# A change to a kernel

A Trainium2 kernel in raw Bass. Each change is traced through the code before it is run; then its result is given, and at the end why.

## The inputs

From the reference program:

~~~python
kernel_name = 'mk_gnn_resnorm_d2_gnn_r8_156d92'
~~~

The reference program's inputs, by name, type and shape:

~~~text
x: float32 [6250, 128]
src: int32 [106250]
dst: int32 [106250]
L0_gnn_W_in: float32 [128, 256]
L0_gnn_b_in: float32 [256]
L0_gnn_router_W: float32 [3, 512, 8]
L0_gnn_router_b: float32 [3, 8]
L0_gnn_weak_W: float32 [3, 4, 256, 256]
L0_gnn_weak_b: float32 [3, 4, 256]
L0_gnn_strong_W1: float32 [3, 4, 256, 512]
L0_gnn_strong_b1: float32 [3, 4, 512]
L0_gnn_strong_W2: float32 [3, 4, 512, 256]
L0_gnn_strong_b2: float32 [3, 4, 256]
L0_gnn_conf_W: float32 [3, 256, 1]
L0_gnn_conf_b: float32 [3, 1]
L0_gnn_W_out: float32 [256, 128]
L0_gnn_b_out: float32 [128]
L1_gnn_W1: float32 [128, 128]
L1_gnn_a_src1: float32 [4, 32]
L1_gnn_a_dst1: float32 [4, 32]
L1_gnn_b1: float32 [128]
L1_gnn_W2: float32 [128, 128]
L1_gnn_a_src2: float32 [1, 128]
L1_gnn_a_dst2: float32 [1, 128]
L1_gnn_b2: float32 [128]
~~~

## The kernel

This version passes the check below. Parts that the changes do not touch are left out, as marked.

~~~python
import concourse.bass as bass
from concourse import mybir
from contextlib import ExitStack
F32 = mybir.dt.float32
BF16 = mybir.dt.bfloat16
I32 = mybir.dt.int32
U32 = mybir.dt.uint32
ALU = mybir.AluOpType
ACT = mybir.ActivationFunctionType
AX = mybir.AxisListType
P = 128
N = 6250
E = 106250
GROUPS = -(-N // P)
NP = GROUPS * P
ET = 832
EP = ET * P
DUMMY = NP
IN, H, LAYERS = 128, 256, 3
LOOPS = 3750
NW, NS = 4, 4
# ... lines 22 to 25 left out
SLOTS = 4
RING = 32
UNITS = RING // SLOTS
# ... lines 29 to 31 left out
RUN = 64
COLS = GROUPS * RUN + RUN
SMAX = E + GROUPS * LEAST + 2 * RING
CAP = SMAX + RUN
STRIDE = 12
BATCH = 4
# ... lines 38 to 44 stand in the diff
EPS_LN = 1e-5
EPS_GAT = 1e-16
def w(eng, sem, value):
    if not (isinstance(value, int) and value <= 0):
        eng.wait_ge(sem, value)
def gnn_kernel(nc, x, src, dst, W_in, b_in, router_W, router_b, weak_W, weak_b, strong_W1, strong_b1,
# ... lines 51 to 53 left out
    with ctx:
        def sb(name, shape, dt=F32):
            return ctx.enter_context(nc.sbuf_tensor(name, shape, dt))
        def sem(name):
            return ctx.enter_context(nc.semaphore(name))
        def dram(name, shape, dt=F32):
            return nc.dram_tensor(name, shape, dt, kind="Internal").ap()
        hidden_tab = [dram(f"hidden_tab{i}", [NP + 1, H]) for i in range(LAYERS)]
# ... lines 62 to 64 left out
        PART_ROWS = (0, 32, 64)
        h_res = sb("h_res", [P, GROUPS, H])
        x_res = sb("x_res", [P, GROUPS, IN])
# ... lines 68 to 72 left out
        ring = sb("ring", [P, RING, H])
# ... lines 74 to 77 left out
        cum_full = sb("cum_full", [1, GROUPS + 1], I32)
        most_i = sb("most_i", [1, 1], I32)
        before_cut = sb("before_cut", [P, GROUPS + 1, SLOTS])
        gcut = sb("gcut", [P, GROUPS + 1])
        ad = [sb(f"ad{i}", [P, GROUPS, HEADS]) for i in range(2)]
# ... lines 83 to 91 stand in the diff
        w2_w = wbuf[:, 6144:10240].rearrange("p (c s n) -> p c s n", c=4, s=NS)
        from_cut = wbuf[:, GROUPS * GW:GROUPS * GW + GROUPS * GSLOTS].rearrange("p (g s) -> p g s", s=GSLOTS)
        to_cut = wbuf[:, GROUPS * (GW + GSLOTS):GROUPS * (GW + 2 * GSLOTS)].rearrange("p (g s) -> p g s", s=GSLOTS)
        gat_rows = h_res[:, :, 0:GW]
        iota = sb("iota", [P, P])
        iota_b = sb("iota_b", [P, P], BF16)
        ident = sb("ident", [P, P])
# ... lines 99 to 108 stand in the diff
        bucket = sb("bucket", [P, GROUPS], BF16)
        bkt_first = sb("bkt_first", [P, 1])
        zeros = wbuf[:, z_at + 3 * P:z_at + 4 * P]
        rank = sb("rank", [P, GROUPS])
# ... lines 113 to 133 left out
        wk_parts = sb("wk_parts", [P, LAYERS, NW * H], BF16)
# ... lines 135 to 146 left out
        part = sb("part", [P, H])
        agg_flat = agg_team_t[:].rearrange("p k n -> p (k n)")
        strong = [sb(f"strong{i}", [P, 4, TEAM * P]) for i in range(2)]
        weak = [sb(f"weak{i}", [P, NW, H]) for i in range(2)]
        scaled_d = sb("scaled_d", [P, TEAM, H])
        scaled = [scaled_a, scaled_b, scaled_c, scaled_d]
        from_cur = sb("from_cur", [P, SLOTS])
        prep_room = weak[1][:].rearrange("p e n -> p (e n)")
        iota_i = prep_room[:, 0:P].bitcast(I32)
# ... lines 156 to 173 stand in the diff
        y, y_neg, y_exp = (room[1][:, i * P:(i + 1) * P] for i in range(3))
        logit_t = sb("logit_t", [NE + 1, TEAM * P])
        logit = sb("logit", [P, TEAM, NE + 1])
        top = sb("top", [P, TEAM, 8])
# ... lines 178 to 184 left out
        x1 = [agg_flat[:, i * IN:(i + 1) * IN] for i in range(2)]
        x1_t = [agg_flat[:, (2 + i) * IN:(3 + i) * IN] for i in range(2)]
# ... lines 187 to 199 left out
        ps_w1 = [bank("ps_w1a"), bank("ps_w1b")]
        ps_weak = [bank("ps_weak_a"), bank("ps_weak_b")]
        ps_gate = bank("ps_gate")
        ps_moe = bank("ps_moe")
        ps_tr = bank("ps_tr")
        ps_sum = bank("ps_sum")
        ps_mo = [ps_gate, ps_moe]
# ... lines 207 to 221 stand in the diff
        staged = [sem(f"staged{h}") for h in range(2)]
        half_begun, arrived, round_gathered, ring_free, table_done = (sem(n) for n in (
            "half_begun", "arrived", "round_gathered", "ring_free", "table_done"))
        hcur_ready, agg_ready, tr_ready, tr_copied = sem("hcur_ready"), sem("agg_ready"), sem("tr_ready"), sem("tr_copied")
        lgT_ready, lgT_copied, logits_ready, logits_copied, top_ready, exp_ready, gates_ready = (sem(n) for n in (
            "lgT_ready", "lgT_copied", "logits_ready", "logits_copied", "top_ready", "exp_ready", "gates_ready"))
        w1_ready, relu_ready, w2_ready, mo_copied, mo_added = (sem(n) for n in (
            "w1_ready", "relu_ready", "w2_ready", "mo_copied", "mo_added"))
        weak_ready, weak_copied, weak_added, h_done = sem("weak_ready"), sem("weak_copied"), sem("weak_added"), sem("h_done")
        s_parts, s_strong_parts = sem("s_parts"), sem("s_strong_parts")
        hout_ready, houtT_ready, houtT_copied, b_out_ready, z_ready, var_ready, rstd_ready = (sem(n) for n in (
            "hout_ready", "houtT_ready", "houtT_copied", "b_out_ready", "z_ready", "var_ready", "rstd_ready"))
        x1_ready, x1T_ready, x1T_copied, row_ready, row_done = (sem(n) for n in (
            "x1_ready", "x1T_ready", "x1T_copied", "row_ready", "row_done"))
        shift_ready, p_ready, neg_ready, nexp_ready, z_done = (sem(n) for n in (
            "shift_ready", "p_ready", "neg_ready", "nexp_ready", "z_done"))
        s_out, x_kept = sem("s_out"), sem("x_kept")
        x_landed = [sem(f"x_landed{c}") for c in range(4)]
        block = ctx.enter_context(nc.Block())
        n_par = [0]
        def span_of(eng, g, table):
            return (eng.value_load(table[0:1, bass.ds(g, 1)], min_val=0, max_val=SMAX),
                    eng.value_load(table[0:1, bass.ds(g + 1, 1)], min_val=1, max_val=SMAX))
        def all_slots(eng):
            return eng.value_load(cum_full[0:1, GROUPS:GROUPS + 1], min_val=RING, max_val=SMAX)
        WT_DMAS = 2 * 2 + 4
# ... lines 248 to 254 stand in the diff
                sp.dma_start(o, i).then_inc(s_par, 16)
                n_par[0] += 1
            par(w_in[:], W_in)
            par(b_in_r[:], b_in.rearrange("(a n) -> a n", a=1))
# ... lines 259 to 264 left out
            with nc.allow_non_contiguous_dma(reason="a few columns of weights"):
# ... lines 266 to 273 left out
                par(gat_b[1][:], b2.rearrange("(a n) -> a n", a=1).to_broadcast([P, P]))
                for k, (a_s, a_d) in enumerate(((a_src1, a_dst1), (a_src2, a_dst2))):
                    for h in range(HEADS):
                        rows = slice(HID * h, HID * h + HID) if k == 0 else slice(0, P)
                        vec = slice(h, h + 1) if k == 0 else slice(0, 1)
# ... lines 279 to 298 stand in the diff
            sp.wait_ge(s_slotst, 16)
            sp.wait_ge(s_long, 1)
            total = all_slots(sp)
            bodies = total // RING
            for r in range(LAYERS + 2):
                if r < LAYERS:
                    if r:
                        sp.wait_ge(w2_ready, r * BATCHES * 2 * NS)
# ... lines 307 to 314 left out
                if r:
                    sp.wait_ge(round_gathered, r)
                for half in range(2):
                    sp.dma_start(stage[:, half, :], slot_tab[:, half * RING // 2:(half + 1) * RING // 2])\
                        .then_inc(staged[half], 16)
                if r == 0:
                    sp.wait_ge(s_slotst_rest, 16)
                with sp.Fori(1, bodies) as i:
                    for half in range(2):
                        if r < LAYERS:
                            sp.wait_ge(arrived, bodies * (UNITS * r) + i * UNITS + (r + 1 - UNITS + (half + 1) * UNITS // 2))
                        else:
                            k = r - LAYERS
                            sp.wait_ge(garrived, bodies * (GUNITS * k) + i * GUNITS + (k + 1 - GUNITS + (half + 1) * GUNITS // 2))
                        sp.dma_start(stage[:, half, :], slot_tab[:, bass.ds(i * RING + half * RING // 2, RING // 2)])\
                            .then_inc(staged[half], 16)
            sp.wait_ge(s_out, 16 * GROUPS)
        @block.gpsimd
        def _(pool):
# ... lines 334 to 337 left out
            nc.gpsimd.memset(gat_a[0][:], 0.0)
            nc.gpsimd.memset(gat_a[1][:], 0.0)
            nc.gpsimd.memset(wk_parts[:], 0.0)
# ... lines 341 to 347 stand in the diff
            nc.gpsimd.affine_select(out=ident[:], in_=ident[:], compare_op=ALU.not_equal, fill=1.0,
# ... lines 349 to 354 stand in the diff
            nc.gpsimd.iota(meta[:, :, 0], pattern=[[P, GROUPS]], base=0, channel_multiplier=1)
            nc.gpsimd.memset(meta[:, :, 3], 0)
# ... lines 357 to 365 stand in the diff
                        pool.drain()
# ... lines 367 to 375 stand in the diff
                                        in_=meta[:, g, :], in_offset=None).then_inc(s_scat, 16)
            pool.wait_ge(s_perm, 16)
            for g in range(GROUPS):
# ... lines 379 to 388 stand in the diff
                pool.wait_ge(s_slotst, 16)
                pool.wait_ge(s_slotst_rest, 16)
                with pool.Fori(0, GROUPS) as g:
# ... lines 392 to 395 left out
                    with pool.Fori(c0, c1) as c:
# ... lines 397 to 401 left out
                        pool.indirect_dma_start(out=long_raw[:], out_offset=None, in_=src.rearrange("(a e) -> a e", a=1),
                                                in_offset=bass.IndirectOffsetOnAxis(ap=long_idx[:, 0:1], axis=1)).then_inc(s_longrun, 16)
# ... lines 404 to 413 left out
                        with nc.allow_non_contiguous_dma(reason="one column"):
                            pool.dma_start(slot_tab[:, bass.ds(c, 1)], long_raw[:]).then_inc(s_longst, 16)
# ... lines 416 to 422 left out
            for r in range(LAYERS + 2):
                table = hidden_tab[r] if r < LAYERS else gat_tab[r - LAYERS]
                width = H if r < LAYERS else GW
                def gather(b):
                    return pool.indirect_dma_start(out=ring[:, b, 0:width], out_offset=None, in_=table,
                                                   in_offset=bass.IndirectOffsetOnAxis(ap=stage[:, b * 2 // RING, b % (RING // 2):b % (RING // 2) + 1], axis=0))
                def open_half(b, nth):
                    if b % (RING // 2) == 0:
                        pool.wait_ge(staged[b * 2 // RING], nth * 16 + 16)
                        pool.sem_inc(half_begun, 1)
                def hidden_rows(i):
                    for b in range(RING):
# ... lines 435 to 439 left out
                        gather(b).then_inc(gathered[b // SLOTS], 16)
                def attention_rows(i):
                    for b in range(RING):
                        open_half(b, bodies * LAYERS + i)
                        if b % GSLOTS == SLOTS // 2:
                            pool.wait_ge(gring_free, i * GUNITS + (b // GSLOTS + 2))
                            pool.wait_ge(ggathered[(b // GSLOTS - 1) % GUNITS], i * (16 * GSLOTS) + 16 * GSLOTS)
                            pool.sem_inc(garrived, 1)
# ... lines 448 to 456 left out
                if r < LAYERS:
                    pool.wait_ge(gathered[UNITS - 1], bodies * (16 * SLOTS * (r + 1)) + 16 * SLOTS)
                    pool.sem_inc(arrived, 1)
                else:
                    pool.wait_ge(ggathered[GUNITS - 1], bodies * (16 * GSLOTS * (r - LAYERS + 1)) + 16 * GSLOTS)
                    pool.sem_inc(garrived, 1)
                pool.sem_inc(round_gathered, 1)
                if r == LAYERS - 1:
                    pool.wait_ge(agg_ready, LAYERS * BATCHES)
                    for g in range(GROUPS):
                        pool.indirect_dma_start(out=x_ring[:, g, :], out_offset=None, in_=x,
                                                in_offset=bass.IndirectOffsetOnAxis(ap=perm[:, g, 0:1], axis=0))\
                            .then_inc(ggathered[GUNITS - 1] if g < GSLOTS else x_landed[(g - GSLOTS) // (3 * TEAM)], 16)
                for g in range(GROUPS):
                    ids = bass.IndirectOffsetOnAxis(ap=perm[:, g, 0:1], axis=0)
                    if r < LAYERS - 1:
                        pool.wait_ge(h_done, r * BATCHES + g // TEAM + 1)
# ... lines 474 to 484 left out
                    pool.wait_ge(table_done, 16 * GROUPS * (r + 1))
        @block.vector
        def _(dve):
# ... lines 488 to 513 stand in the diff
            nc.vector.tensor_tensor_scan(hist[:, 1, :], hist[:, 0, :], zeros[0:GROUPS, :], 0.0, ALU.add, ALU.add)
            dve.drain().then_inc(s_tot, 1)
            dve.wait_ge(s_pre, 1)
            nc.vector.tensor_copy(row_pre[:], ps_sum[0:GROUPS, 256:257])
            dve.drain()
# ... lines 519 to 533 stand in the diff
            nc.vector.tensor_copy(bkt_count[:], ps_sum[:, 0:GROUPS])
            dve.drain()
            nc.vector.tensor_tensor_scan(bkt_sum[:], bkt_count[:], zeros[:, 0:GROUPS], 0.0, ALU.add, ALU.add)
            dve.drain().then_inc(s_bscan, 1)
# ... lines 538 to 544 left out
            for g in range(0, GROUPS, BATCH):
# ... lines 546 to 549 left out
                nc.vector.tensor_tensor(sort_tmp[:, 0:n, :], own, bucket1h[:, g:g + n, :], ALU.mult).then_inc(s_rank, n)
# ... lines 551 to 573 left out
            def each(a):
# ... lines 575 to 578 left out
            dve.drain()
            nc.vector.tensor_scalar(rdeg[:], deg_p[:], 1.0, None, ALU.max)
            nc.vector.tensor_scalar(last_at, deg_p[:], -1.0, None, ALU.add)
            nc.vector.tensor_scalar(loop_on[:], node, float(LOOPS), None, ALU.is_lt)
# ... lines 583 to 589 stand in the diff
            nc.vector.tensor_scalar(run_f, run_raw.rearrange("p g k -> p (g k)"), float(-DUMMY), None, ALU.add)
            dve.drain()
            nc.vector.tensor_tensor(run_m, run_m, run_f, ALU.mult)
            dve.drain()
# ... lines 594 to 635 left out
            def compact(g):
                at = dve.value_load(cum_at[0:1, bass.ds(g, 1)], min_val=0, max_val=COLS - RUN)
# ... lines 638 to 764 left out
            for r in range(LAYERS):
                def step(q, size, after, tail=True, meanwhile=()):
# ... lines 767 to 827 left out
            for k in range(2):
# ... lines 829 to 854 left out
                def turn(done, g):
# ... lines 856 to 901 left out
                    if ends and k == 0:
# ... lines 903 to 905 left out
                        nc.vector.tensor_tensor(x1[0][:], y[:], y_exp[:], ALU.add).then_inc(x1_ready, 1)
# ... lines 907 to 909 left out
                def units(c0, c1, g):
                    seen = (gused + GROUPS) * k + g
                    base = gall_of * k
# ... lines 913 to 929 left out
                with dve.Fori(gall_of * k + gused, gall_of * (k + 1)) as q:
                    dve.wait_ge(garrived, q + (k + 2))
                    dve.sem_inc(gring_free, 1)
            variances(0, GROUPS)
            dve.wait_ge(rstd_ready, 3)
            with dve.Fori(0, GROUPS) as g:
                xg = x_res[:, bass.ds(g, 1), :].rearrange("p a n -> p (a n)")
                nc.vector.tensor_scalar(xg, xg, ln_mv[:, bass.ds(g, 1), 0:1].rearrange("p a n -> p (a n)"), ln_r[:, 2, bass.ds(g, 1)],
                                        ALU.subtract, ALU.mult).then_inc(z_done, 1)
        @block.scalar
        def _(act):
            act.wait_ge(s_prepP, 1)
            nc.scalar.activation(b1_t[:], ps_weak[0][:, 0:LAYERS * NS * 4], ACT.Copy)
            act.drain().then_inc(s_prepP, 1)
            for k in range(2):
                act.wait_ge(s_prepP, 3 + 4 * k)
                nc.scalar.activation(gat_wt[:], ps_weak[0][:, 128:256], ACT.Copy)
                act.drain().then_inc(s_prepP, 1)
# ... lines 948 to 960 stand in the diff
                act.wait_ge(s_compact, i * 2 + 2)
                nc.scalar.activation(slots_sb[:, bass.ds(at, RUN)], run_raw[:, bass.ds(i * 2 + 1, 1), :].rearrange("p a k -> p (a k)"),
                                     ACT.Copy).then_inc(s_compact, 1)
            def take_h(r, q, size):
                n = q + r * BATCHES
                if r == 0:
                    act.wait_ge(s_hperm, 16 * GROUPS)
                    act.wait_ge(s_long, 1)
                    act.wait_ge(s_dummy, 16 * (LAYERS + 4))
                else:
                    act.wait_ge(h_done, q + ((r - 1) * BATCHES + 1))
                w(act, tr_ready, n * 4 - 2)
                nc.scalar.activation(h_cur4[:, 0:size, :], h_res[:, bass.ds(q * TEAM, size), :], ACT.Copy).then_inc(hcur_ready, 1)
            def take_t(r, q, size, half):
                n = q + r * BATCHES
                act.wait_ge(tr_ready, n * 4 + (half + 1))
                into = h_team_t if half < 2 else agg_team_t
                nc.scalar.activation(into[:, half % 2, 0:size * P], ps_team[half % 2][:, 0:size * P], ACT.Copy).then_inc(tr_copied, 1)
            def logits_t(r, q, size):
                act.wait_ge(lgT_ready, q + (r * BATCHES + 1))
                nc.scalar.activation(logit_t[:, 0:size * P], ps_tr[0:NE + 1, 0:size * P], ACT.Identity, bias=rt_bias[:, r:r + 1]).then_inc(lgT_copied, 1)
# ... lines 982 to 987 left out
            def gate_exp(r, q, size):
                act.wait_ge(top_ready, q + (r * BATCHES + 1))
                nc.scalar.activation(ex[:, 0:size, :], ex_in[:, 0:size, :], ACT.Exp).then_inc(exp_ready, 1)
            def relu(r, q, size, s):
                n = q + r * BATCHES
                w(act, w2_ready, n * 2 * NS + 2 * (s - 1))
                for c in range(4):
                    k = (r * NS + s) * 4 + c
                    act.wait_ge(w1_ready, n * 16 + (s * 4 + c + 1))
                    nc.scalar.activation(strong[s % 2][:, c, 0:size * P], ps_w1[c % 2][:, 0:size * P], ACT.Relu, bias=b1_t[:, k:k + 1]).then_inc(relu_ready, 1)
            def scale_strong(r, q, size, s):
                n = q + r * BATCHES
                w(act, mo_added, n * NS + (s + 1 - NS))
                for j in range(size):
                    if j % 2 == 0:
                        act.wait_ge(w2_ready, n * 2 * NS + (2 * s + j // 2 + 1))
# ... lines 1004 to 1027 left out
            for r in range(LAYERS):
                def step(q, size, after, tail=True):
# ... lines 1030 to 1101 left out
            def table_operand(k, g, odd):
                act.wait_ge(x1T_ready, g + (k * GROUPS + 1))
                nc.scalar.activation(x1_t[odd][:], ps_w1[odd][:, 0:P], ACT.Copy).then_inc(x1T_copied, 1)
            def table_row(k, g, odd):
                act.wait_ge(row_ready, g + (k * GROUPS + 1))
                row = gat_rows[:, bass.ds(g, 1), :].rearrange("p a n -> p (a n)")
# ... lines 1108 to 1136 left out
            with act.Fori(0, GROUPS) as g:
                weights(1, g)
            all_rstd(3, 0, GROUPS)
        @block.tensor
# ... lines 1141 to 1146 stand in the diff
                pe.wait_ge(s_prepP, 2 + 4 * k)
                nc.tensor.transpose(ps_weak[0][:, 128:256], gat_w[k][:, 0:P], ident[:]).then_inc(s_prepP, 1)
# ... lines 1149 to 1181 stand in the diff
            last.then_inc(s_bsum, 1)
            pe.wait_ge(s_bscan, 1)
            mm(ps_sum[:, 128:129], tri[:], bkt_sum[:, GROUPS - 1:GROUPS], start=True, stop=True).then_inc(s_below, 1)
            pe.wait_ge(s_base, 1)
            for g in range(GROUPS):
                own = (ps_gate, ps_moe)[g // BATCH % 2][:, g % BATCH * P:(g % BATCH + 1) * P]
# ... lines 1188 to 1193 stand in the diff
            mm(ps_sum[:, 128:128 + GROUPS + 1], kmax[:].to_broadcast([GROUPS, P]), tri[0:GROUPS, 0:GROUPS + 1], start=True, stop=True)
            nc.tensor.transpose(ps_sum[0:1, 256:256 + GROUPS], kmax[:], ident[0:GROUPS, 0:GROUPS]).then_inc(s_cumP, 1)
            def turn_h(r, q, size):
                n = q + r * BATCHES
# ... lines 1198 to 1222 left out
            def turn_logits(r, q, size):
                pe.wait_ge(lgT_copied, q + (r * BATCHES + 1))
# ... lines 1225 to 1254 left out
            def turn_state(r, q, done, size):
                pe.wait_ge(hout_ready, done + 1)
                for k in range(2):
                    pe.wait_ge((lgT_copied, logits_copied)[k], q + (r * BATCHES + 1))
# ... lines 1259 to 1261 left out
            def project(done, size):
                pe.wait_ge(houtT_copied, done * 2 + 2)
                for j in range(size):
                    o = ps_tr[:, j * IN:(j + 1) * IN]
                    mm(o, ones_row[:], b_out_r[:], start=True, stop=False)
                    for k in range(2):
# ... lines 1268 to 1273 stand in the diff
                        second(r, q - 1, TEAM, NS - 1)
                    turn_agg(r, q, size)
                    router(r, q, size)
                    strong_first(r, q, size, 0)
# ... lines 1278 to 1303 left out
            def batch_operand(b):
                n = min(BATCH, GROUPS - b * BATCH)
                pe.wait_ge(x1_ready, b * BATCH + n)
                if b == 0:
                    pe.wait_ge(z_ready, BATCHES)
                if b > 1:
                    pe.wait_ge(x1T_copied, (b - 1) * BATCH)
# ... lines 1311 to 1313 left out
            def batch_rows(b):
                n = min(BATCH, GROUPS - b * BATCH)
                pe.wait_ge(x1T_copied, b * BATCH + n)
                if b > 1:
                    pe.wait_ge(row_done, (b - 1) * BATCH)
                for j in range(n):
                    o = (ps_w1, ps_weak)[b % 2][j // 2][:, j % 2 * (P + 2 * HEADS):(j % 2 + 1) * (P + 2 * HEADS)]
                    mm(o, h_team_t[:, b % 2, j * P:(j + 1) * P], gat_w[0][:], start=True, stop=True).then_inc(row_ready, 1)
# ... lines 1322 to 1365 left out
~~~

## The check

Each version is built for the chip and then run in the instruction-level simulator with its race detector on. The run must end, and the outputs must be finite and agree with the reference within bounds. A version can fail by a data race, a semaphore race, a deadlock, NaN or inf, wrong values, a read of memory that it has not written, or a refusal by the build. The simulator fills memory that was never written with NaN and refuses most reads of bytes that still belong to an earlier tile. The race detector takes semaphore waits and drains, with what follows from them, as order. Queue order serves between TensorE's matmuls and transposes, except in the row-tile case below; on another engine it does not order a compute instruction's write after an earlier compute instruction's read, whatever the distance. It also counts as data races, when nothing orders them, two engines on one PSUM bank and 32-partition quadrant, reads included; two matmuls from different row tiles of one tiling mode into one bank and quadrant; and two Pool instructions in which different Q7 cores both read or both write the same 16 partitions, the cores being counted from each operand's start partition. A wait on an engine's compute instruction covers its earlier compute instructions. Most reads of SBUF or PSUM bytes last written under another tensor's name are refused, padding included.

## Change 1, to the kernel above

~~~diff
--- before.py
+++ after.py
@@ -38,7 +38,10 @@
 TEAM = 4
 TEAMS = GROUPS // TEAM
 BATCHES = TEAMS + 1
-HIST = 8
+SROWS = 64
+SCOLS = ET // SROWS
+DCHUNK = 13
+EARLY_X = 6
 EARLY = (TEAMS - 1) * TEAM
 LOWEST = -1.5e38
 DUMMY_SCORE = -1.0e38
@@ -83,9 +86,8 @@
         wbuf = sb("wbuf", [P, 10240])
         run_raw = wbuf[:, 0:GROUPS * RUN].bitcast(I32).rearrange("p (g k) -> p g k", k=RUN)
         slots_sb = wbuf[:, GROUPS * RUN:GROUPS * RUN + COLS].bitcast(I32)
-        bias_f = wbuf[:, 0:LAYERS * NW * H]
+        dst_rows = wbuf[:, 0:GROUPS * P].rearrange("p (g e) -> p g e", e=P)
         d_at = GROUPS * RUN + COLS
-        bias_s = wbuf[:, d_at:d_at + LAYERS * NS * H]
         bucket1h = wbuf[:, d_at:d_at + GROUPS * P // 2].bitcast(BF16).rearrange("p (g b) -> p g b", b=P)
         wk_w = wbuf[:, 0:2048].rearrange("p (k n) -> p k n", k=2)
         w1_w = wbuf[:, 2048:6144].rearrange("p (k s n) -> p k s n", k=2, s=NS)
@@ -99,10 +101,9 @@
         ones_b = sb("ones_b", [P, P], BF16)
         ones_row = sb("ones_row", [1, P])
         dummy_score = sb("dummy_score", [1, HEADS])
-        lo_i = ring[:, 0:4, :].rearrange("p a b -> p (a b)")[:, 0:ET].bitcast(I32)
-        lo_b = ring[:, 4:6, :].rearrange("p a b -> p (a b)").bitcast(BF16)[:, 0:ET]
-        strong_parts = ring[:, 8:14, :].rearrange("p a b -> p (a b)").bitcast(BF16)[:, 0:LAYERS * NS * H]
-        hi_b = ring[:, 6:8, :].rearrange("p a b -> p (a b)").bitcast(BF16)[:, 0:ET]
+        ring_flat = ring[:].rearrange("p a b -> p (a b)")
+        bias_f, bias_s = (ring_flat[:, i * LAYERS * NS * H:(i + 1) * LAYERS * NS * H] for i in range(2))
+        strong_parts = ring_flat[:, 2 * LAYERS * NS * H:2 * LAYERS * NS * H + LAYERS * NS * H // 2].bitcast(BF16)
         z_at = d_at + GROUPS * P // 2
         hist = wbuf[0:GROUPS, z_at:z_at + 3 * P].rearrange("p (a n) -> p a n", n=P)
         row_pre = sb("row_pre", [GROUPS, 1])
@@ -156,18 +157,24 @@
         row_i = prep_room[:, P:2 * P].bitcast(I32)
         tri = prep_room[:, 2 * P:3 * P]
         tri_b = prep_room[:, 3 * P:3 * P + P // 2].bitcast(BF16)
-        zero_b = prep_room[:, 3 * P + P // 2:4 * P].bitcast(BF16)
+        up_one, wrap = (weak[0][:].rearrange("p e n -> p (e n)")[:, i * P:(i + 1) * P] for i in range(2))
         b1_rows = prep_room[0:LAYERS * NS * 4, 4 * P:5 * P]
         meta = prep_room[:, 5 * P:5 * P + GROUPS * 4].bitcast(I32).rearrange("p (g c) -> p g c", c=4)
         rank_i = prep_room[:, 5 * P + GROUPS * 4:5 * P + GROUPS * 7].bitcast(I32).rearrange("p (a g) -> p a g", g=GROUPS)
         w_in = agg_flat[:, 4 * P:4 * P + H]
         b_in_r = agg_flat[0:1, 4 * P + H:4 * P + 2 * H]
         dummy_row = h_flat[0:1, 0:H]
-        deg_n, off_n, bkt_count, bkt_sum, bkt_base = (part[:, i * GROUPS:(i + 1) * GROUPS] for i in range(5))
+        deg_n, bkt_count, bkt_sum, bkt_base = (part[:, i * GROUPS:(i + 1) * GROUPS] for i in range(4))
+        off_all = part[:, 4 * GROUPS:5 * GROUPS + 1]
+        off_n = off_all[:, 0:GROUPS]
         room = [t[:].rearrange("p c n -> p (c n)") for t in strong]
-        lo1h = room[0][:, 0:HIST * P].bitcast(BF16).rearrange("p (a t n) -> p a t n", a=2, n=P)
-        hi1h = room[0][:, HIST * P:HIST * (P + GROUPS)].bitcast(BF16).rearrange("p (a t n) -> p a t n", a=2, n=GROUPS)
-        dst_i = room[1][:, 0:ET].bitcast(I32)
+        lo1h = room[0][0:SROWS, 0:SCOLS * P // 2].bitcast(BF16).rearrange("p (t n) -> p t n", n=P)
+        hi1h = room[0][0:SROWS, SCOLS * P // 2:SCOLS * P // 2 + (SCOLS * GROUPS + 1) // 2].bitcast(BF16)[:, 0:SCOLS * GROUPS].rearrange("p (t n) -> p t n", n=GROUPS)
+        sample, lo_i = (room[1][0:SROWS, i * SCOLS:(i + 1) * SCOLS].bitcast(I32) for i in range(2))
+        lo_b, hi_b = (room[1][0:SROWS, (2 + i) * SCOLS:(3 + i) * SCOLS].bitcast(BF16)[:, 0:SCOLS] for i in range(2))
+        row_f, in_row = (room[1][:, P + i * GROUPS:P + (i + 1) * GROUPS] for i in range(2))
+        row_at = room[1][:, P + 2 * GROUPS:P + 3 * GROUPS].bitcast(I32)
+        x_nat_t = [scaled_d[:].rearrange("p j n -> p (j n)")[:, i * BATCH * P:(i + 1) * BATCH * P] for i in range(2)]
         sort_tmp = room[1][:, ET:ET + 4 * P].rearrange("p (a n) -> p a n", n=P)
         node, last_at = (room[1][:, ET + 4 * P + i * GROUPS:ET + 4 * P + (i + 1) * GROUPS] for i in range(2))
         terms = room[0][:, 0:(GSLOTS + 1) * HEADS * HC].rearrange("p (s h c) -> p s h c", h=HEADS, c=HC)
@@ -207,15 +214,16 @@
         ps_team = [ps_tr, ps_sum]
         s_const, s_ints, s_par, s_xin, s_dummy, s_wts = (sem(n) for n in (
             "s_const", "s_ints", "s_par", "s_xin", "s_dummy", "s_wts"))
-        s_1h, s_1h_used, s_hist, s_tot, s_pre, s_off, s_offT = (sem(n) for n in (
-            "s_1h", "s_1h_used", "s_hist", "s_tot", "s_pre", "s_off", "s_offT"))
+        s_1h, s_hist, s_tot, s_pre, s_off, s_offT, s_rows, s_first, s_next = (sem(n) for n in (
+            "s_1h", "s_hist", "s_tot", "s_pre", "s_off", "s_offT", "s_rows", "s_first", "s_next"))
+        row_landed = [sem(f"row_landed{c}") for c in range(-(-GROUPS // DCHUNK))]
         s_bkt, s_bsum, s_bscan, s_below, s_base, s_own, s_rank, s_meta, s_scat, s_perm = (sem(n) for n in (
             "s_bkt", "s_bsum", "s_bscan", "s_below", "s_base", "s_own", "s_rank", "s_meta", "s_scat", "s_perm"))
         s_runs, s_hperm, s_degp, s_degT, s_kmax, s_cumP, s_cum, s_compact, s_slots, s_slotst, s_slotst_rest, s_long, s_longrun, s_longst = (sem(n) for n in (
             "s_runs", "s_hperm", "s_degp", "s_degT", "s_kmax", "s_cumP", "s_cum", "s_compact", "s_slots",
             "s_slotst", "s_slotst_rest", "s_long", "s_longrun", "s_longst"))
-        s_xc, s_xT, s_xTs, s_h0, s_h0s, s_h0st, s_prep, s_prepP = (sem(n) for n in (
-            "s_xc", "s_xT", "s_xTs", "s_h0", "s_h0s", "s_h0st", "s_prep", "s_prepP"))
+        s_xT, s_xTs, s_h0, s_h0s, s_h0st, s_prep, s_prepP = (sem(n) for n in (
+            "s_xT", "s_xTs", "s_h0", "s_h0s", "s_h0st", "s_prep", "s_prepP"))
         gathered = [sem(f"gathered{u}") for u in range(UNITS)]
         ggathered = [sem(f"ggathered{u}") for u in range(GUNITS)]
         garrived, gring_free = sem("garrived"), sem("gring_free")
@@ -248,7 +256,8 @@
         PAR_DMAS = 5 + 6 + 4 * LAYERS + 2 * (2 + 2 * HEADS)
         @block.sync
         def _(sp):
-            sp.dma_start(dst_i[:], dst.rearrange("(p t) -> p t", p=P)).then_inc(s_ints, 16)
+            with nc.allow_non_contiguous_dma(reason="each 128th of the targets"):
+                sp.dma_start(sample, dst.rearrange("(p t e) -> p t e", t=SCOLS, e=P)[:, :, 0]).then_inc(s_ints, 16)
             sp.dma_start(x_res[:], x.rearrange("(g p) n -> p g n", p=P)).then_inc(s_xin, 16)
             sp.wait_ge(s_prep, 1)
             def par(o, i):
@@ -279,20 +288,25 @@
                         par(gat_a[k][rows, h:h + 1], a_s[vec, :].rearrange("a c -> c a"))
                         par(gat_a[k][rows, HEADS + h:HEADS + h + 1], a_d[vec, :].rearrange("a c -> c a"))
             sp.wait_ge(s_const, 1)
-            sp.wait_ge(s_parts, 1)
-            for row in PART_ROWS:
-                sp.dma_start(wk_parts[row + 1:row + 2, :, :].rearrange("p l n -> p (l n)"), strong_parts[row:row + 1, :]).then_inc(s_strong_parts, 16)
             for t in hidden_tab:
                 sp.dma_start(t[DUMMY:DUMMY + 1, :], dummy_row[:, :]).then_inc(s_dummy, 16)
             for t in gat_tab:
                 sp.dma_start(t[DUMMY:DUMMY + 1, 0:GW - HEADS], dummy_row[:, 0:GW - HEADS]).then_inc(s_dummy, 16)
                 sp.dma_start(t[DUMMY:DUMMY + 1, GW - HEADS:GW], dummy_score[:, :]).then_inc(s_dummy, 16)
-            with sp.Fori(0, GROUPS) as g:
-                sp.wait_ge(s_h0s, g + 1)
-                sp.dma_start(hidden_tab[0][bass.ds(g * P, P), :], h_res[:, bass.ds(g, 1), :].rearrange("p a n -> p (a n)"))\
-                    .then_inc(s_h0st, 16)
+            def keep_h0(b):
+                n = min(BATCH, GROUPS - b * BATCH)
+                sp.wait_ge(s_h0s, b * 2 + (n + 1) // 2)
+                sp.dma_start(hidden_tab[0][b * BATCH * P:(b * BATCH + n) * P, :].rearrange("(j p) n -> p j n", p=P),
+                             h_res[:, b * BATCH:b * BATCH + n, :]).then_inc(s_h0st, 16)
+            for b in range(EARLY_X + 2):
+                keep_h0(b)
             sp.wait_ge(s_scat, 16 * GROUPS)
             sp.dma_start(perm[:], meta_tab.rearrange("(p g) c -> p g c", p=P)).then_inc(s_perm, 16)
+            for b in range(EARLY_X + 2, BATCHES):
+                keep_h0(b)
+            sp.wait_ge(s_parts, 1)
+            for row in PART_ROWS:
+                sp.dma_start(wk_parts[row + 1:row + 2, :, :].rearrange("p l n -> p (l n)"), strong_parts[row:row + 1, :]).then_inc(s_strong_parts, 16)
             sp.wait_ge(s_slots, 1)
             sp.dma_start(slot_tab[:, 0:RING], slots_sb[:, 0:RING]).then_inc(s_slotst, 16)
             sp.dma_start(slot_tab[:, RING:COLS], slots_sb[:, RING:COLS]).then_inc(s_slotst_rest, 16)
@@ -341,7 +355,8 @@
             nc.gpsimd.memset(ident[:], 0.0)
             nc.gpsimd.memset(tri[:], 1.0)
             nc.gpsimd.memset(ones_b[:], 1.0)
-            nc.gpsimd.memset(zero_b[:], 0.0)
+            nc.gpsimd.memset(up_one, 0.0)
+            nc.gpsimd.memset(wrap, 0.0)
             nc.gpsimd.memset(ones_row[:], 1.0)
             pool.drain().then_inc(s_prep, 1)
             nc.gpsimd.tensor_copy(iota[:], iota_i[:])
@@ -349,6 +364,9 @@
                                     base=0, pattern=[[-1, P]], channel_multiplier=1)
             nc.gpsimd.affine_select(out=tri[:], in_=tri[:], compare_op=ALU.is_gt, fill=0.0,
                                     base=0, pattern=[[1, P]], channel_multiplier=-1)
+            nc.gpsimd.affine_select(out=up_one, in_=up_one, compare_op=ALU.not_equal, fill=1.0,
+                                    base=-1, pattern=[[-1, P]], channel_multiplier=1)
+            nc.gpsimd.memset(wrap[0:1, P - 1:P], 1.0)
             pool.drain()
             nc.gpsimd.tensor_copy(iota_b[:], iota[:])
             nc.gpsimd.tensor_copy(tri_b[:], tri[:])
@@ -357,9 +375,11 @@
             nc.gpsimd.iota(row_i[:], pattern=[[0, P]], base=0, channel_multiplier=1)
             nc.gpsimd.memset(long_dummy[:], DUMMY)
             pool.drain().then_inc(s_const, 1)
-            pool.wait_ge(s_par, 16 * PAR_DMAS)
-            weak_parts = wk_parts[:].rearrange("p l n -> p (l n)")
-            for rest, parts in ((bias_s, strong_parts), (bias_f, weak_parts)):
+            pool.wait_ge(s_rows, 1)
+            for g in range(GROUPS):
+                pool.indirect_dma_start(out=dst_rows[:, g, :].bitcast(I32), out_offset=None, in_=dst.rearrange("(a e) -> a e", e=P),
+                                        in_offset=bass.IndirectOffsetOnAxis(ap=row_at[:, g:g + 1], axis=0)).then_inc(row_landed[g // DCHUNK], 16)
+            def split(rest, parts):
                 for nth, row in enumerate(PART_ROWS):
                     nc.gpsimd.tensor_copy(parts[row:row + 1, :], rest[row:row + 1, :])
                     for _ in range(nth):
@@ -367,9 +387,9 @@
                         nc.gpsimd.tensor_tensor(rest[row:row + 1, :], rest[row:row + 1, :], parts[row:row + 1, :], ALU.subtract)
                         pool.drain()
                         nc.gpsimd.tensor_copy(parts[row:row + 1, :], rest[row:row + 1, :])
-                if parts is strong_parts:
-                    pool.drain().then_inc(s_parts, 1)
-            pool.drain().then_inc(s_parts, 1)
+                pool.drain().then_inc(s_parts, 1)
+            pool.wait_ge(s_par, 16 * PAR_DMAS)
+            split(bias_s, strong_parts)
             pool.wait_ge(s_meta, 1)
             for g in range(GROUPS):
                 pool.indirect_dma_start(out=meta_tab, out_offset=bass.IndirectOffsetOnAxis(ap=rank_i[:, 2, g:g + 1], axis=0),
@@ -379,10 +399,12 @@
                 pool.indirect_dma_start(out=run_raw[:, g, :], out_offset=None, in_=src.rearrange("(a e) -> a e", a=1),
                                         in_offset=bass.IndirectOffsetOnAxis(ap=perm[:, g, 1:2], axis=1))\
                     .then_inc(gathered[UNITS - 1] if g < SLOTS else s_runs, 16)
-            pool.wait_ge(s_h0st, 16 * GROUPS)
+            pool.wait_ge(s_h0st, 16 * BATCHES)
             for g in range(GROUPS):
                 pool.indirect_dma_start(out=h_res[:, g, :], out_offset=None, in_=hidden_tab[0],
                                         in_offset=bass.IndirectOffsetOnAxis(ap=perm[:, g, 0:1], axis=0)).then_inc(s_hperm, 16)
+            split(bias_f, wk_parts[:].rearrange("p l n -> p (l n)"))
+            pool.wait_ge(s_strong_parts, 16 * len(PART_ROWS))
             pool.wait_ge(s_cum, 1)
             most = pool.value_load(most_i[0:1, 0:1], min_val=1, max_val=E)
             with pool.If(most > RUN):
@@ -488,26 +510,19 @@
             dve.sem_inc(ring_free, UNITS)
             dve.sem_inc(gring_free, GUNITS)
             nc.vector.memset(zeros[:], 0.0)
-            nc.vector.memset(slots_sb, DUMMY)
+            nc.vector.memset(off_all[:, GROUPS:GROUPS + 1], float(E))
             dve.wait_ge(s_ints, 16)
             dve.wait_ge(s_const, 1)
-            nc.vector.tensor_scalar(lo_i, dst_i[:], 127, None, ALU.bitwise_and)
-            nc.vector.tensor_scalar(dst_i[:], dst_i[:], 7, None, ALU.logical_shift_right)
+            nc.vector.tensor_scalar(lo_i, sample, 127, None, ALU.bitwise_and)
+            nc.vector.tensor_scalar(sample, sample, 7, None, ALU.logical_shift_right)
             dve.drain()
             nc.vector.tensor_copy(lo_b, lo_i)
-            nc.vector.tensor_copy(hi_b, dst_i[:])
-            dve.drain()
-            dve.sem_inc(s_1h_used, 2)
-            with dve.Fori(0, ET // (4 * HIST)) as i:
-                for step in range(4):
-                    half = step % 2
-                    dve.wait_ge(s_1h_used, i * 4 + (step + 1))
-                    at = bass.ds(i * 4 * HIST + step * HIST, HIST)
-                    nc.vector.tensor_tensor(lo1h[:, half, :, :], iota_b[:].unsqueeze(1).to_broadcast([P, HIST, P]),
-                                            lo_b[:, at].unsqueeze(2).to_broadcast([P, HIST, P]), ALU.is_equal)
-                    last = nc.vector.tensor_tensor(hi1h[:, half, :, :], iota_b[:, 0:GROUPS].unsqueeze(1).to_broadcast([P, HIST, GROUPS]),
-                                                   hi_b[:, at].unsqueeze(2).to_broadcast([P, HIST, GROUPS]), ALU.is_equal)
-                    last.then_inc(s_1h, 1)
+            nc.vector.tensor_copy(hi_b, sample)
+            dve.drain()
+            nc.vector.tensor_tensor(lo1h, iota_b[0:SROWS, :].unsqueeze(1).to_broadcast([SROWS, SCOLS, P]),
+                                    lo_b.unsqueeze(2).to_broadcast([SROWS, SCOLS, P]), ALU.is_equal)
+            nc.vector.tensor_tensor(hi1h, iota_b[0:SROWS, 0:GROUPS].unsqueeze(1).to_broadcast([SROWS, SCOLS, GROUPS]),
+                                    hi_b.unsqueeze(2).to_broadcast([SROWS, SCOLS, GROUPS]), ALU.is_equal).then_inc(s_1h, 1)
             dve.wait_ge(s_hist, 1)
             nc.vector.tensor_copy(hist[:, 0, :], ps_sum[0:GROUPS, 0:P])
             dve.drain()
@@ -519,15 +534,30 @@
             nc.vector.scalar_tensor_tensor(hist[:, 2, :], hist[:, 1, :], row_pre[:], hist[:, 0, :], ALU.add, ALU.subtract)
             dve.drain().then_inc(s_off, 1)
             dve.wait_ge(s_offT, 1)
-            nc.vector.tensor_copy(deg_n[:], ps_tr[:, 0:GROUPS])
-            nc.vector.tensor_copy(off_n[:], ps_tr[:, P:P + GROUPS])
+            nc.vector.tensor_scalar(row_f, ps_tr[:, P:P + GROUPS], -1.0, 0.0, ALU.add, ALU.max)
+            dve.drain()
+            nc.vector.tensor_copy(row_at, row_f)
+            dve.drain().then_inc(s_rows, 1)
+            for c, landed in enumerate(row_landed):
+                those = slice(c * DCHUNK, min(c * DCHUNK + DCHUNK, GROUPS))
+                count = min(DCHUNK, GROUPS - c * DCHUNK)
+                dve.wait_ge(landed, 16 * count)
+                nc.vector.tensor_tensor(dst_rows[:, those, :], dst_rows[:, those, :].bitcast(I32),
+                                        meta[:, those, 0].unsqueeze(2).to_broadcast([P, count, P]), ALU.is_lt)
+                dve.drain()
+                nc.vector.tensor_reduce(in_row[:, those], dst_rows[:, those, :], AX.X, ALU.add)
+            dve.drain()
+            nc.vector.scalar_tensor_tensor(off_n, row_f, float(P), in_row, ALU.mult, ALU.add)
+            dve.drain().then_inc(s_first, 1)
+            nc.vector.memset(slots_sb, DUMMY)
+            dve.wait_ge(s_next, 1)
+            nc.vector.tensor_tensor(deg_n, ps_tr[:, 0:GROUPS], off_n, ALU.subtract)
             dve.drain()
             nc.vector.tensor_scalar(bucket[:], deg_n[:], float(P - 1), None, ALU.min)
             nc.vector.tensor_scalar(row_i[:], row_i[:], 1, None, ALU.bitwise_and)
             dve.drain()
             nc.vector.tensor_copy(odd_rows[:], row_i[:])
             nc.vector.tensor_scalar(even_rows[:], row_i[:], 0.0, None, ALU.is_equal)
-            dve.wait_ge(s_parts, 2)
             nc.vector.tensor_tensor(bucket1h, iota_b[:].unsqueeze(1).to_broadcast([P, GROUPS, P]),
                                     bucket[:].unsqueeze(2).to_broadcast([P, GROUPS, P]), ALU.is_equal).then_inc(s_bkt, 1)
             dve.wait_ge(s_bsum, 1)
@@ -583,7 +613,7 @@
             dve.drain()
             nc.vector.reciprocal(rdeg[:], rdeg[:])
             nc.vector.tensor_scalar(node, node, float(-DUMMY), None, ALU.add)
-            dve.wait_ge(s_h0s, GROUPS)
+            dve.wait_ge(s_h0s, GROUPS // 2 + 1)
             nc.vector.tensor_tensor(runs, places, each(last_at), ALU.is_equal)
             dve.wait_ge(gathered[UNITS - 1], 16 * SLOTS)
             dve.wait_ge(s_runs, 16 * (GROUPS - SLOTS))
@@ -948,13 +978,22 @@
                 act.wait_ge(s_prepP, 5 + 4 * k)
                 nc.scalar.activation(gat_w[k][:, P:P + 2 * HEADS], ps_weak[1][:, 0:2 * HEADS], ACT.Copy)
                 act.drain().then_inc(s_prepP, 1)
-            act.wait_ge(s_xin, 16)
-            with act.Fori(0, GROUPS) as g:
-                nc.scalar.activation(x1[0][:], x_res[:, bass.ds(g, 1), :].rearrange("p a n -> p (a n)"), ACT.Copy).then_inc(s_xc, 1)
-                act.wait_ge(s_xT, g + 1)
-                nc.scalar.activation(x1_t[0][:], ps_w1[0][:, 0:P], ACT.Copy).then_inc(s_xTs, 1)
-                act.wait_ge(s_h0, g + 1)
-                nc.scalar.activation(h_res[:, bass.ds(g, 1), :].rearrange("p a n -> p (a n)"), ps_w1[1][:, 0:H], ACT.Copy).then_inc(s_h0s, 1)
+            def natural_t(b):
+                n = min(BATCH, GROUPS - b * BATCH)
+                act.wait_ge(s_xT, b + 1)
+                nc.scalar.activation(x_nat_t[b % 2][:, 0:n * P], ps_weak[b % 2][:, 0:n * P], ACT.Copy).then_inc(s_xTs, 1)
+            def natural_h(b):
+                for half in range(2):
+                    g = b * BATCH + 2 * half
+                    n = min(2, GROUPS - g)
+                    if n > 0:
+                        act.wait_ge(s_h0, b * 2 + half + 1)
+                        nc.scalar.activation(h_res[:, g:g + n, :].rearrange("p j n -> p (j n)"), ps_w1[half][:, 0:n * H], ACT.Copy).then_inc(s_h0s, 1)
+            natural_t(0)
+            for b in range(BATCHES):
+                if b + 1 < BATCHES:
+                    natural_t(b + 1)
+                natural_h(b)
             act.wait_ge(s_cum, 1)
             with act.Fori(0, GROUPS // 2) as i:
                 at = act.value_load(cum_at[0:1, bass.ds(i * 2 + 1, 1)], min_val=0, max_val=COLS - RUN)
@@ -1141,6 +1180,14 @@
         def _(pe):
             mm = nc.tensor.matmul
             pe.wait_ge(s_const, 1)
+            pe.wait_ge(s_1h, 1)
+            for t in range(SCOLS):
+                last = mm(ps_sum[0:GROUPS, 0:P], hi1h[:, t, :], lo1h[:, t, :], start=t == 0, stop=t == SCOLS - 1)
+            last.then_inc(s_hist, 1)
+            pe.wait_ge(s_tot, 1)
+            mm(ps_sum[0:GROUPS, 256:257], tri[0:GROUPS, 0:GROUPS], hist[:, 1, P - 1:P], start=True, stop=True).then_inc(s_pre, 1)
+            pe.wait_ge(s_off, 1)
+            nc.tensor.transpose(ps_tr[:, P:P + GROUPS], hist[:, 2, :], ident[0:GROUPS, 0:GROUPS]).then_inc(s_offT, 1)
             pe.wait_ge(s_par, 16 * PAR_DMAS)
             nc.tensor.transpose(ps_weak[0][:, 0:LAYERS * NS * 4], b1_rows[:], ident[0:LAYERS * NS * 4, 0:LAYERS * NS * 4]).then_inc(s_prepP, 1)
             for k in range(2):
@@ -1149,33 +1196,30 @@
                 pe.wait_ge(s_prepP, 4 + 4 * k)
                 mm(ps_weak[1][:, 0:2 * HEADS], gat_wt[:], gat_a[k][:], start=True, stop=True).then_inc(s_prepP, 1)
             pe.wait_ge(s_prepP, 10)
-            def count(i, step):
-                pe.wait_ge(s_1h, i * 4 + (step + 1))
-                for t in range(HIST):
-                    last = mm(ps_sum[0:GROUPS, 0:P], hi1h[:, step % 2, t, :], lo1h[:, step % 2, t, :], start=False, stop=False)
-                last.then_inc(s_1h_used, 1)
-            def first_state(g, i, step):
-                pe.wait_ge(s_xc, g + 1)
-                nc.tensor.transpose(ps_w1[0][:, 0:P], x1[0][:], ident[:]).then_inc(s_xT, 1)
-                count(i, step)
-                pe.wait_ge(s_xTs, g + 1)
-                mm(ps_w1[1][:, 0:H], ones_row[:], b_in_r[:], start=True, stop=False)
-                mm(ps_w1[1][:, 0:H], x1_t[0][:], w_in[:], start=False, stop=True).then_inc(s_h0, 1)
-                count(i, step + 1)
-                pe.wait_ge(s_h0s, g + 1)
-            mm(ps_sum[0:GROUPS, 0:P], zero_b[:, 0:GROUPS], zero_b[:], start=True, stop=False)
-            with pe.Fori(0, GROUPS // 2) as i:
-                first_state(i * 2, i, 0)
-                first_state(i * 2 + 1, i, 2)
-            first_state(GROUPS - 1, GROUPS // 2, 0)
-            for step in range(2, 4 * (ET // (4 * HIST) - GROUPS // 2)):
-                count(GROUPS // 2 + step // 4, step % 4)
-            mm(ps_sum[0:GROUPS, 0:P], zero_b[:, 0:GROUPS], zero_b[:], start=False, stop=True).then_inc(s_hist, 1)
-            pe.wait_ge(s_tot, 1)
-            mm(ps_sum[0:GROUPS, 256:257], tri[0:GROUPS, 0:GROUPS], hist[:, 1, P - 1:P], start=True, stop=True).then_inc(s_pre, 1)
-            pe.wait_ge(s_off, 1)
-            nc.tensor.transpose(ps_tr[:, 0:GROUPS], hist[:, 0, :], ident[0:GROUPS, 0:GROUPS])
-            nc.tensor.transpose(ps_tr[:, P:P + GROUPS], hist[:, 2, :], ident[0:GROUPS, 0:GROUPS]).then_inc(s_offT, 1)
+            def natural_t(b):
+                w(pe, s_xTs, b - 1)
+                for g in range(b * BATCH, min(b * BATCH + BATCH, GROUPS)):
+                    last = nc.tensor.transpose(ps_weak[b % 2][:, g % BATCH * P:(g % BATCH + 1) * P], x_res[:, g, :], ident[:])
+                last.then_inc(s_xT, 1)
+            def natural_h(b):
+                pe.wait_ge(s_xTs, b + 1)
+                for half in range(2):
+                    if b:
+                        pe.wait_ge(s_h0s, b * 2 + half - 1)
+                    for g in range(b * BATCH + 2 * half, min(b * BATCH + 2 * half + 2, GROUPS)):
+                        o = ps_w1[half][:, g % 2 * H:(g % 2 + 1) * H]
+                        mm(o, ones_row[:], b_in_r[:], start=True, stop=False)
+                        last = mm(o, x_nat_t[b % 2][:, g % BATCH * P:(g % BATCH + 1) * P], w_in[:], start=False, stop=True)
+                        if g % 2 or g == GROUPS - 1:
+                            last.then_inc(s_h0, 1)
+            pe.wait_ge(s_xin, 16)
+            natural_t(0)
+            for b in range(EARLY_X):
+                natural_t(b + 1)
+                natural_h(b)
+            pe.wait_ge(s_first, 1)
+            mm(ps_tr[:, 0:GROUPS], up_one, off_n, start=True, stop=False)
+            mm(ps_tr[:, 0:GROUPS], wrap, off_all[:, 1:GROUPS + 1], start=False, stop=True).then_inc(s_next, 1)
             pe.wait_ge(s_bkt, 1)
             for g in range(GROUPS):
                 last = mm(ps_sum[:, g:g + 1], bucket1h[:, g, :], ones_b[:, 0:1], start=True, stop=True)
@@ -1188,6 +1232,10 @@
                 w(pe, s_rank, (g // BATCH - 1) * BATCH)
                 mm(own, bkt_base[:, g:g + 1].to_broadcast([P, P]), ident[:], start=True, stop=False)
                 mm(own, tri_b[:], bucket1h[:, g, :], start=False, stop=True).then_inc(s_own, 1)
+            for b in range(EARLY_X, BATCHES):
+                if b + 1 < BATCHES:
+                    natural_t(b + 1)
+                natural_h(b)
             pe.wait_ge(s_degp, 1)
             nc.tensor.transpose(ps_tr[0:GROUPS, 256:384], deg_p[:], ident[:]).then_inc(s_degT, 1)
             pe.wait_ge(s_kmax, 1)
@@ -1268,6 +1316,7 @@
                         last = mm(o, state_t[:, k, j * P:(j + 1) * P], w_out[:, k, :], start=False, stop=k == 1)
                 last.then_inc(b_out_ready, 1)
             pe.wait_ge(s_strong_parts, 16 * len(PART_ROWS))
+            pe.wait_ge(s_parts, 2)
             for r in range(LAYERS):
                 def step(q, size, after, tail=True):
                     if tail:
~~~

### Trace

1. Hunks in order.
- Constants: HIST goes; SROWS=64, SCOLS=832//64=13, DCHUNK=13, EARLY_X=6.
- wbuf views: `bias_f`/`bias_s` leave wbuf; `dst_rows` takes wbuf[0:6272].
- ring views: biases and `strong_parts` now in ring.
- weak[0] gets `up_one`, `wrap`; `part` is re-cut with `off_all`; strong[0]/strong[1] hold the smaller one-hots, `sample`, `row_f`, `in_row`, `row_at`; scaled_d holds `x_nat_t`.
- Semaphores: s_1h_used and s_xc go; s_rows, s_first, s_next and four row_landed come.
- SP: sampled load, batched `keep_h0`, strong-part DMAs moved later.
- Pool: shift matrices, 49 row gathers, bias splitting cut in two.
- DVE: histogram of samples, row search, differences. ACT and PE: batched first state on ps_weak and ps_w1. PE gains `pe.wait_ge(s_parts, 2)`.

2. Spaces. GROUPS=49, COLS=3200, so slots_sb is 3136..6336 and d_at=6336; bucket1h ends at 9472, hist at 9856, zeros at 9984. `dst_rows` ends at 6272, inside run_raw plus slots_sb, clear of hist and bucket1h. Ring: 3072+3072+1536=7680 of 8192. part: off_all is 196..246 of 256. room[0]: 832+319=1151 of 2048. room[1]: sample to 13, lo_i to 26, lo_b to 39, hi_b to 52, row_at to 275, sort_tmp from 832. x_nat_t: 2×512 in scaled_d's 1024. All fit, and no new sb tensor is made. Net semaphores grow by five.

3. Does the sampling compute the same offsets? The old load `(p t)` with 832 columns makes dst 106496 long; 64·13·128 is the same. The kernel already read each node's edges as a run from a prefix sum, so targets are sorted. hist counts the row heads equal to a node; hist[:,2] is the count c of heads below node n. Row c−1 is the last with a head below n, and `-1.0, 0.0, ALU.add, ALU.max` gives max(c−1,0). For c=0 the count inside row 0 is 0. For node 6250 and up, provided padding lies above every node (the old histogram needed it outside hi 0..48), heads 0..830 are real, row 830 has 10 real edges, and 830·128+10=106250=E. Offset agrees with the old one.

4. Layout of comparison: transpose of [49,128] puts node g·128+p at partition p, column g; `iota(meta[:, :, 0], pattern=[[P, GROUPS]], ... channel_multiplier=1)` is the same node. Pool writes it before s_const, and DVE waits s_const. The in-place compare reads int32 and writes fp32 at the same addresses; `dve.drain()` separates it from the reduce.

5. Next offsets. `affine_select(out=up_one, base=-1, pattern=[[-1, P]], channel_multiplier=1)` fills 1 where k=p+1, so the product gives off[p+1,g]. wrap[0,127]=1 adds off_all[0,g+1] into p=127; column 49 is E from the memset. Both matrices were zeroed before the s_prep drain, and the fills come before a drain ahead of s_const. Values stay below 2^24. `deg_n` subtracts with one PSUM input, which is legal for VectorE. The numbers hold.

6. Histogram matmuls: lhsT [64,49], rhs [64,128], bf16, element-aligned, all starting at partition 0, so one row tile. start at t=0, 12 accumulating after it, and nothing else enters ps_sum until s_tot. ps_sum column 256 comes after DVE's copy drained. ps_tr columns 128.. are read before s_rows and s_first; the s_next pair writes ps_tr only after s_first. Closed by these waits.

7. Same-engine hazard on DVE: lo_i reads `sample`, then the shift overwrites it with no drain. Is this new? The lines keep the former pair on dst_i exactly, with a smaller shape; it is a rewrite of a pattern, not an added order. The stated rule for a write after an earlier read makes it a doubt, not shown harmless by any wait; it stays as residual risk. The other new DVE pairs have drains: row_f→row_at, in_row→off_n, off_n→slots memset.

8. Row gathers. Pool waits s_rows, which follows a drain after row_at. Chunk sizes are 13, 13, 13, 10; DVE waits 16·count on each, the total for that semaphore, so only full landing passes. slots_sb memset follows the last read of dst_rows and a drain. run_raw gathers come after s_perm, hence after s_meta, hence after DVE's dst_rows work.

9. PE/ACT batches. BATCHES=13. First: t(0) to ps_weak[0], t(1) to ps_weak[1] with no wait; prior ACT reads of those banks are covered by s_prepP 10. h(0) waits s_xTs 1. t(2) waits s_xTs≥1, so ps_weak[0] was copied. h(1) waits s_h0s 1 then 2 before reusing ps_w1[0], ps_w1[1]. Middle, b=6: t(7) waits s_xTs 6. ACT's t(b+1) overwrites x_nat_t of b−1 after its own h(b−1) waited s_h0 ≥ 2b, so PE reads are over. Last, b=12: g=48 only, waits 23 and 24 are met, s_h0 becomes 25 by `g == GROUPS - 1`, and s_h0s ends at 25. DVE's `GROUPS // 2 + 1` is 25. Two start groups in one ps_w1 bank: the first is complete before the second clears bits, so no sum is lost.

10. SP: keep_h0(b) waits 2b+2, last 24+1=25. 13 DMAs; Pool waits 16·13, so h_res gathers come after all reads. Could SP's wait for batches 6 and 7 before s_scat deadlock? PE reaches them after the rank loop, which needs only DVE's s_rank; DVE there needs s_first, s_next, s_bscan and row_landed, and Pool gives the latter before its s_par and s_meta waits. SP then goes to the perm DMA. No cycle.

11. Removed DVE `s_parts 2` wait: it guarded bucket1h against bias_s, which now lies in ring. Ring's first gather comes after split(bias_f)'s drain and `pool.wait_ge(s_strong_parts, 48)`. SP's strong DMAs need s_parts 1, given before s_meta; they write partitions 1, 33, 65 while Pool writes 0, 32, 64. PE waits both before using wk_parts. Pool's split runs single-partition operands, each on the first core counted from its start.

12. Aliases whose writers are left out (scaled_d, weak[0] in preparation, `places`, `runs`) cannot be checked here. The printed later writers, relu and scale_strong on ACT, come after ACT has waited for s_h0.

13. Weighing: no certain fault was met. The riskiest new access is the in-place row search on dst_rows over wbuf, closed by `dve.wait_ge(landed, 16 * count)` with the drains and s_first; next is the ps_w1 reuse, closed by `pe.wait_ge(s_h0s, b * 2 + half - 1)`. Residual risk is a race with an unseen alias. The forecast is a pass.

Verdict before the run: it passes the check (chance of passing: 77 in 100).

### Result

The version failed with a data race.

~~~text
RaceCondition: Serialization hazard (Pool instruction with Q7 core 2 reading SBUF partitions 32-47 then Pool instruction with Q7 core 0 reading SBUF partitions 32-47): the earlier instruction completes at semaphore $115 >= 208 and engine Pool has only waited for $115 >= 0 when the current instruction issues; two Q7 cores both reading, or both writing, the same 16 SBUF partitions at the same time can corrupt data and hang the Pool engine (seen on trn2 hardware). Make the Pool engine wait for the earlier instruction's completion before it issues the current one.
Earlier instruction:
I-411 :  PL DMACopy out=[dt.int32@wbuf_set+1536:[[10240, 128], [1, 128]]] in=[dt.int32@in_dst_set:[[128, 832], [1, 128]], dt.int32@strong1_set+238:[[2048, 128], [1, 1]], R[Pool_last_index_409]] queue=qPoolDynamic mode=Copy oob_is_err=True cce_op=AluOpType.bypass single_packet=False ant_dge_precooked=False  update:S[row_landed0]+=16
Current instruction:
I-522 :  PL TensorCopy out=[dt.bfloat16@ring_set+536576:[[16384, 1], [1, 3072]]] in=[dt.float32@ring_set+265216:[[8192, 1], [1, 3072]]] 
~~~

## Trying a fix

I-411 is the row gather for g=12: output `wbuf` 12·128=1536, index `row_at` at 128+98+12=238 in `strong1`. Its operand starts at partition 0, so core 2 reads 32-47. I-522 is the first copy in `split(bias_s, strong_parts)` at row 32: counted from that start, core 0 reads the same partitions. The 13 gathers raise `row_landed0` to 208. DVE waits for that, but Pool goes on after `s_par` only. The change put the gathers directly before the split.

Pool itself has to wait for all four chunks. The same slip stands before `split(bias_f, ...)`: the `run_raw` and `h_res` gathers read `perm` on 128 partitions, and `s_h0st` covers neither. There `gathered[UNITS - 1]`, `s_runs` and `s_hperm` are needed. Waits at the splits leave every gather early.

~~~diff
--- before.py
+++ after.py
@@ -390,4 +390,6 @@
                 pool.drain().then_inc(s_parts, 1)
             pool.wait_ge(s_par, 16 * PAR_DMAS)
+            for c, landed in enumerate(row_landed):
+                pool.wait_ge(landed, 16 * min(DCHUNK, GROUPS - c * DCHUNK))
             split(bias_s, strong_parts)
             pool.wait_ge(s_meta, 1)
@@ -404,4 +406,7 @@
                 pool.indirect_dma_start(out=h_res[:, g, :], out_offset=None, in_=hidden_tab[0],
                                         in_offset=bass.IndirectOffsetOnAxis(ap=perm[:, g, 0:1], axis=0)).then_inc(s_hperm, 16)
+            pool.wait_ge(gathered[UNITS - 1], 16 * SLOTS)
+            pool.wait_ge(s_runs, 16 * (GROUPS - SLOTS))
+            pool.wait_ge(s_hperm, 16 * GROUPS)
             split(bias_f, wk_parts[:].rearrange("p l n -> p (l n)"))
             pool.wait_ge(s_strong_parts, 16 * len(PART_ROWS))
~~~

The first waits count 208, 208, 208 and 160, the full sums of 13, 13, 13 and 10 gathers. The later ones count 64, 720 and 784. All those DMAs are already issued by Pool, so no cycle arises, and the drain in each split orders its copies before later gathers. The metadata scatters are ordered through `s_scat` and `s_perm`. The remaining risk is a second race in the new aliases or in left-out lines, hidden by the early stop. Chance of passing: 77 in 100.

The patched version passed the check.

The run confirms the patch under the check; it was not run on a chip. It cures the fault: Pool now waits for full completion of the reads that the message names. No run had the first hunk without the second, so the need for the second rests on the code. Given up is the overlap of `split(bias_s, strong_parts)` with the row gathers, and of `split(bias_f, ...)` with the run and `h_res` gathers. The early gathers and the later weak split stay.

## Why change 1 failed

The deciding rule, that two Q7 cores may not both read or both write the same 16 partitions unordered, comes from the stated check. The Trainium skill's GPSIMD page adds that consecutive Pool instructions are no barrier between cores. Before the change, both splits stood ahead of the first printed Pool gather or scatter. The message says the hazard was seen on trn2 hardware, so on a chip it can corrupt data and hang the Pool engine.

The trace in hindsight. Step 11 went wrong: "Pool's split runs single-partition operands, each on the first core counted from its start." That fact makes the hazard, yet it was used to close the step. The start at 32 or 64 was not paired with the 128-partition gathers in front of it.

Step 8 found that DVE waits 16·count on each `row_landed` and took that as enough, without asking what Pool itself had waited for. The diff shows the gather loop ahead of `pool.wait_ge(s_par, 16 * PAR_DMAS)` and the first split, with no Pool wait on `row_landed`. The same look after the `s_hperm` gathers would have shown the second place. Step 13 inherits the error: it names the row search as the riskiest access, closed by DVE's wait, and leaves an unseen alias as the residual risk, while the fault lay in printed lines.

Step 7's doubt about `sample` is not borne out by the run: the patched version keeps those lines and passes, which settles nothing for the chip. Step 10 lists `s_first` and `s_bscan` among what DVE needs; DVE raises both and PE waits for them, which does not change its finding that there is no cycle. The sizes and semaphore values in steps 2, 9 and 10 hold.

To carry over. When a change brings together Pool instructions, indirect DMAs included, whose operands start at different partitions, count the cores from each operand's start. Where different cores both read or both write the same 16 partitions, the earlier instruction must be complete before Pool issues the later one. Another engine's wait gives that order only where Pool then waits for that engine.
